# A change to a kernel

A Trainium2 kernel in Tile for eight cores. Each change is traced through the code before it is run; then its result is given, and at the end why.

## The inputs

From the reference program:

~~~python
kernel_name = 'mk_metaformer_d1_conv_nchw256_007682'
~~~

The reference program's inputs, by name, type and shape, before any split over the cores:

~~~text
x: bfloat16 [4, 256, 64, 64]
L0_conv_weight: bfloat16 [256, 256, 3, 3]
L0_conv_bias: bfloat16 [256]
L0_conv_offset_w: bfloat16 [18, 256, 3, 3]
L0_conv_offset_b: bfloat16 [18]
L0_ffn_router_w: bfloat16 [8, 256]
L0_ffn_w1: bfloat16 [8, 256, 256]
L0_ffn_b1: bfloat16 [8, 256]
L0_ffn_w2: bfloat16 [8, 256, 256]
L0_ffn_b2: bfloat16 [8, 256]
~~~

## The kernel

This version passes the check below.

~~~python
import numpy as np
import ml_dtypes
import concourse.bass as bass
import concourse.tile as tile
from concourse import mybir
from contextlib import ExitStack
F32 = mybir.dt.float32
F16 = mybir.dt.float16
BF16 = mybir.dt.bfloat16
U16 = mybir.dt.uint16
U32 = mybir.dt.uint32
I32 = mybir.dt.int32
ALU = mybir.AluOpType
ACTF = mybir.ActivationFunctionType
NT = 4
R = 8
WP = 72
E = 8
REACH = 3.0
SP = (0, 1)
C = 192
PAD = 0
M = 18 * 576
def input_shard_spec():
    return {"x": (("core_a", "core_b"), None, None, None)}
def V(ap, dims, off=0):
    return bass.AP(ap.tensor, ap.offset + off, [list(ap.ap[0])] + [list(d) for d in dims])
class K:
    def __init__(self, tc, ins, outs, es):
        self.tc, self.nc, self.ins, self.out, self.es = tc, tc.nc, ins, outs[0], es
    def constants(self):
        nc = self.nc
        tab = np.zeros((4, 32, 16, 2, 8), np.float32)
        m, r2, p8 = np.arange(16)[:, None, None], np.arange(2)[None, :, None], np.arange(8)[None, None, :]
        for g in range(4):
            for k in range(9):
                tab[g, k] = (2 * g + r2) + k // 3 - 1 - (m - 4) + 0 * p8
                tab[g, 9 + k] = p8 + 8 * (m % 2) - 4 - m // 2 + k % 3 - 1 + 0 * r2
        cen = (np.eye(256, dtype=np.float32) - 1.0 / 256).reshape(2, 128, 256).transpose(1, 0, 2)
        mk = np.zeros((128, 3), np.float32)
        mk[:, 1] = 1.0
        self.tab_d = nc.inline_tensor(tab.reshape(128, 256).astype(np.float16), "tab")
        self.cen_d = nc.inline_tensor(np.ascontiguousarray(cen).reshape(128, 512).astype(ml_dtypes.bfloat16), "cen")
        self.id16_d = nc.inline_tensor(np.eye(128, dtype=np.float16), "id16")
        self.idb_d = nc.inline_tensor(np.eye(128).astype(ml_dtypes.bfloat16), "idb")
        self.iota_d = nc.inline_tensor(np.tile(np.arange(8, dtype=np.float32), (128, 1)), "iota8")
        p, q = np.arange(128)[:, None], np.arange(128)[None, :]
        g16 = np.concatenate([p < q, np.ones((128, 128)), p % 16 == q % 16, np.tile(q % 16, (128, 1)),
                              np.tile(np.arange(96), (128, 1)), 2 * (p // 16 == np.arange(8))], 1)
        self.g16_d = nc.inline_tensor(g16.astype(np.float16), "g16")
        g32 = np.concatenate([2 * (p + 128 * np.arange(4)), np.tile(C * np.arange(8), (128, 1))], 1)
        self.g32_d = nc.inline_tensor(g32.astype(np.float32), "g32")
        i = np.arange(36)
        base = np.stack([8 * (i // 9) + (i % 9) // 3 - 1, i % 3 - 1], 1).reshape(72)
        tok = np.arange(512)
        rc = np.concatenate([tok // 64, tok % 64])
        p = np.arange(128)[:, None]
        src = np.concatenate([2 * np.arange(32)[None, :] + p // 64, p % 64], 1)
        far = np.concatenate([np.tile(base, (128, 1)), np.tile(rc, (128, 1)), src], 1)
        self.far_d = nc.inline_tensor(far.astype(np.float32), "far")
        self.top_d = nc.inline_tensor(np.tile(np.array([[0, 32]], np.float32), (128, 1)), "top")
        self.mask_d = nc.inline_tensor(mk, "hmask")
    def pools(self):
        tc, es = self.tc, self.es
        self.cst = es.enter_context(tc.sbuf_pool(name="cst", bufs=1))
        self.wk = es.enter_context(tc.sbuf_pool(name="wk", bufs=2))
        self.sp = es.enter_context(tc.sbuf_pool(name="sp", bufs=4))
        self.ps = es.enter_context(tc.psum_pool(name="ps", bufs=1))
        self.pacc = es.enter_context(tc.psum_pool(name="pacc", bufs=1))
        self.dr = es.enter_context(tc.tile_pool(name="dr", bufs=1, space=bass.MemoryType.DRAM))
    def loads(self, early):
        nc, ins, cst = self.nc, self.ins, self.cst
        pid = nc.sync.partition_id()
        half = nc.sync.snap(pid % 2)
        x = ins["x"]
        self.xr = xr = cst.tile([128, 2, 40, 64], BF16, name="xr")
        xv = x.rearrange("b (a p) h w -> p (b a) h w", p=128)
        for lo, n in ((0, 12), (12, 20)):
            nc.sync.dma_start(out=V(xr[:], [[2560, 2], [1, n * 64]], (4 + lo) * 64),
                              in_=xv[:, :, bass.ds(half * 32 + lo, n), :].rearrange("p a r w -> p a (r w)"))
        self.hm = cst.tile([128, 2], F32, name="hm")
        nc.sync.dma_start(out=self.hm[:], in_=self.mask_d[:, bass.ds(half, 2)])
        self.top = early.tile([128, 1], F32, name="top")
        nc.sync.dma_start(out=self.top[:], in_=self.top_d[:, bass.ds(half, 1)])
        self.o32 = early.tile([128, NT, 128], F32, name="o32")
        def halo(lo, at, q=nc.scalar):
            q.dma_start(out=V(xr[:], [[2560, 2], [1, 256]], at * 64),
                                in_=xv[:, :, lo:lo + 4, :].rearrange("p a r w -> p a (r w)"))
        halo(28, 0)
        self.cen = early.tile([128, 2, 256], BF16, name="cen")
        nc.scalar.dma_start(out=self.cen[:], in_=self.cen_d[:, :])
        self.idb = cst.tile([128, 128], BF16, name="idb")
        nc.scalar.dma_start(out=self.idb[:], in_=self.idb_d[:, :])
        self.own = early.tile([18, 256, 9], BF16, name="own")
        nc.scalar.dma_start(out=self.own[:], in_=ins["L0_conv_offset_w"].rearrange("o c a b -> o c (a b)"))
        halo(32, 36, nc.gpsimd)
        self.tab = early.tile([128, 16, 2, 8], F16, name="tab")
        nc.gpsimd.dma_start(out=self.tab[:], in_=self.tab_d[:, :])
        self.id16 = cst.tile([128, 128], F16, name="id16")
        nc.gpsimd.dma_start(out=self.id16[:], in_=self.id16_d[:, :])
        self.obn = cst.tile([1, 2, 9], BF16, name="obn")
        nc.gpsimd.dma_start(out=self.obn[:], in_=ins["L0_conv_offset_b"].rearrange("(u k s) -> u s k", s=2, u=1))
        self.wn = early.tile([128, 2, 256, 9], BF16, name="wn")
        wv = ins["L0_conv_weight"].rearrange("(h o) c a b -> o h c (a b)", o=128)
        for a in range(2):
            nc.gpsimd.dma_start(out=self.wn[:, a], in_=wv[:, a])
        self.onw = cst.tile([128, 128], BF16, name="onw")
        nc.vector.memset(self.onw[:], 1.0 / 256)
        self.one = cst.tile([1, 128], BF16, name="one")
        nc.vector.memset(self.one[:], 1.0)
        self.of = early.tile([128, NT, 2, WP], F16, name="of")
        nc.gpsimd.memset(self.of[:], 0.0)
        self.cT = early.tile([128, 16, 2, WP], F16, name="cT")
        for r2 in range(2):
            nc.gpsimd.tensor_copy(V(self.cT[:], [[144, 16], [8, 9], [1, 8]], r2 * WP), V(self.tab[:], [[16, 16], [0, 9], [1, 8]], r2 * 8))
    def late_loads(self):
        nc, ins, cst = self.nc, self.ins, self.cst
        self.rwn = cst.tile([8, 256], BF16, name="rwn")
        nc.gpsimd.dma_start(out=self.rwn[:], in_=ins["L0_ffn_router_w"][:, :])
        self.b1n = cst.tile([8, 256], BF16, name="b1n")
        nc.gpsimd.dma_start(out=self.b1n[:], in_=ins["L0_ffn_b1"][:, :])
        self.b2n = cst.tile([8, 256], BF16, name="b2n")
        nc.gpsimd.dma_start(out=self.b2n[:], in_=ins["L0_ffn_b2"][:, :])
        self.cbn = cst.tile([2, 128], BF16, name="cbn")
        nc.gpsimd.dma_start(out=self.cbn[:], in_=ins["L0_conv_bias"].rearrange("(a p) -> a p", p=128))
        self.g16 = cst.tile([128, 616], F16, name="g16")
        nc.gpsimd.dma_start(out=self.g16[:], in_=self.g16_d[:, :])
        self.g32 = cst.tile([128, 12], F32, name="g32")
        nc.gpsimd.dma_start(out=self.g32[:], in_=self.g32_d[:, :])
        self.iot = cst.tile([128, 8], F32, name="iot")
        nc.gpsimd.dma_start(out=self.iot[:], in_=self.iota_d[:, :])
        self.w1 = cst.tile([128, E, 2, 256], BF16, name="w1")
        nc.gpsimd.dma_start(out=self.w1[:], in_=ins["L0_ffn_w1"].rearrange("e (a p) f -> p e a f", p=128))
        self.w2 = cst.tile([128, E, 2, 256], BF16, name="w2")
        nc.gpsimd.dma_start(out=self.w2[:], in_=ins["L0_ffn_w2"].rearrange("e (a p) f -> p e a f", p=128))
    def small_weights(self):
        nc, cst, ps, idb = self.nc, self.cst, self.ps, self.idb
        self.owT = owT = cst.tile([128, 9, 2, 32], BF16, name="owT")
        nc.vector.memset(owT[:], 0.0)
        self.obT = cst.tile([1, 32], BF16, name="obT")
        nc.vector.memset(self.obT[:], 0.0)
        nc.vector.tensor_copy(self.obT[:, 0:18], self.obn[:].rearrange("u s k -> u (s k)"))
        pm = ps.tile([128, 18, 18], BF16, name="pm", tag="mi")
        for k in range(9):
            for a in range(2):
                nc.tensor.transpose(pm[:, k * 2 + a, :], V(self.own[:], [[9, 128]], (a * 128) * 9 + k), idb[0:18, 0:18])
        for a in range(2):
            nc.vector.tensor_copy(
                V(owT[:], [[64, 9], [9, 2], [1, 9]], a * 32),
                V(pm[:], [[36, 9], [1, 2], [2, 9]], a * 18))
    def other_weights(self):
        nc, cst, ps, idb = self.nc, self.cst, self.ps, self.idb
        self.rwT = cst.tile([128, 2, 8], BF16, name="rwT")
        self.b1T = cst.tile([128, 2, 8], F32, name="b1T")
        self.b2T = cst.tile([128, 2, 8], F32, name="b2T")
        self.cbT = cst.tile([128, 2], F32, name="cbT")
        pm2 = ps.tile([128, 64], BF16, name="pm2", tag="mi")
        for a in range(2):
            nc.tensor.transpose(pm2[:, a * 8:a * 8 + 8], self.rwn[:, a * 128:(a + 1) * 128], idb[0:8, 0:8])
            nc.tensor.transpose(pm2[:, 16 + a * 8:24 + a * 8], self.b1n[:, a * 128:(a + 1) * 128], idb[0:8, 0:8])
        for a in range(2):
            nc.tensor.transpose(pm2[:, 40 + a * 8:48 + a * 8], self.b2n[:, a * 128:(a + 1) * 128], idb[0:8, 0:8])
        nc.vector.tensor_copy(self.b2T[:], V(pm2[:], [[8, 2], [1, 8]], 40))
        nc.tensor.transpose(pm2[:, 32:34], self.cbn[:], idb[0:2, 0:2])
        nc.vector.tensor_copy(self.rwT[:], V(pm2[:], [[8, 2], [1, 8]]))
        nc.vector.tensor_copy(self.b1T[:], V(pm2[:], [[8, 2], [1, 8]], 16))
        nc.vector.tensor_copy(self.cbT[:], pm2[:, 32:34])
    def conv_weight(self, k):
        nc = self.nc
        if k == 0:
            self.wT = self.cst.tile([128, 9, 2, 256], BF16, name="wT")
        pw = self.ps.tile([128, 2, 256], BF16, name="pw", tag="ph")
        for a in range(2):
            for oh in range(2):
                nc.tensor.transpose(pw[:, a, oh * 128:(oh + 1) * 128],
                                    V(self.wn[:], [[9, 128]], oh * 2304 + a * 128 * 9 + k), self.idb[:])
        nc.scalar.copy(self.wT[:, k], pw[:])
    def rstd(self, pool, pvar, n, eps, masks=()):
        nc = self.nc
        v = pool.tile([128, n], F32, name="v")
        nc.vector.tensor_scalar(v[:], pvar[:], eps, None, op0=ALU.add)
        y = pool.tile([128, n], F32, name="y")
        yi = y[:].bitcast(I32)
        nc.vector.tensor_scalar(yi, v[:].bitcast(I32), 1, None, op0=ALU.logical_shift_right)
        nc.vector.tensor_scalar(yi, yi, -1.0, float(0x5F3759DF), op0=ALU.mult, op1=ALU.add)
        q = pool.tile([128, n], F32, name="q")
        for _ in range(2):
            nc.vector.tensor_tensor(q[:], y[:], y[:], op=ALU.mult)
            nc.vector.scalar_tensor_tensor(q[:], q[:], -0.5, v[:], op0=ALU.mult, op1=ALU.mult)
            nc.vector.scalar_tensor_tensor(y[:], q[:], 1.5, y[:], op0=ALU.add, op1=ALU.mult)
        for lo, msk in masks:
            nc.vector.tensor_scalar(y[:, lo:lo + 2], y[:, lo:lo + 2], msk, None, op0=ALU.mult)
        hl = pool.tile([128, 2, n], BF16, name="hl")
        nc.vector.tensor_copy(hl[:, 0], y[:])
        nc.vector.tensor_tensor(hl[:, 1], y[:], hl[:, 0], op=ALU.subtract)
        return hl
    def spread(self, hl, n, g0, tag):
        nc = self.nc
        prs = self.ps.tile([128, 512], F32, name="prs", tag=tag, bufs=2 if tag == "pp" else 1)
        for g in range(4):
            for p in range(2):
                nc.tensor.matmul(prs[:, g * 128:(g + 1) * 128], V(hl[:], [[0, 128]], p * n + g0 + g), self.idb[:],
                                 start=p == 0, stop=p == 1)
        return prs
    def variance(self, pvar, sq, g0):
        for g in range(4):
            for a in range(2):
                self.nc.tensor.matmul(pvar[:, g0 + g:g0 + g + 1], sq[:, a, g * 128:(g + 1) * 128], self.onw[:, 0:1],
                                      start=a == 0, stop=a == 1)
    def norm_begin(self, ms, early):
        nc, xr, n = self.nc, self.xr, 4 * len(ms)
        if ms[0] == 0:
            self.xn = early.tile([128, 2, 40, 64], F16, name="xn")
            self.xb = early.tile([128, 2, 8, 320], F16, name="xb")
            self.xc = {}
        pvar = None
        for i, m in enumerate(ms):
            sq = self.wk.tile([128, 2, 512], BF16, name="sq")
            if m < 2:
                pxc = self.pacc.tile([128, 2, 512], F32, name="pxc", tag="acc" if m == 0 else "py")
                half = lambda oh: pxc[:, oh]
            else:
                xc = early.tile([128, 2, 512], F16, name="xcs", bufs=3)
            for oh in range(2):
                if m >= 2:
                    ph = self.ps.tile([128, 512], F32, name="pxh", tag="pp", bufs=2)
                    half = lambda oh: ph[:]
                for a in range(2):
                    nc.tensor.matmul(half(oh), self.cen[:, a, oh * 128:(oh + 1) * 128],
                                     V(xr[:], [[1, 512]], a * 2560 + m * 512), start=a == 0, stop=a == 1)
                if m >= 2:
                    nc.scalar.copy(xc[:, oh], ph[:])
            self.xc[m] = pxc if m < 2 else xc
            nc.scalar.activation(sq[:], self.xc[m][:], ACTF.Square)
            if pvar is None:
                pvar = self.ps.tile([128, n], F32, name="pvar", tag="mi")
            self.variance(pvar, sq, 4 * i)
        return pvar
    def norm_rstd(self, ms, pvar, early):
        masks = [(0, self.hm[:, 0:1])] if 0 in ms else [(4 * ms.index(4) + 2, self.hm[:, 1:2])] if 4 in ms else []
        return self.rstd(early, pvar, 4 * len(ms), 1e-6, masks)
    def norm_end(self, ms, hl, early):
        nc, xn, xb, n = self.nc, self.xn, self.xb, 4 * len(ms)
        for i, m in enumerate(ms):
            prs = self.spread(hl, n, 4 * i, "mi" if m % 2 == 0 else "ph")
            if m < 2:
                prc = early.tile([128, 512], F32, name="prc", bufs=2)
                nc.scalar.copy(prc[:], prs[:])
                prs = prc
            nc.vector.tensor_tensor(V(xn[:], [[2560, 2], [1, 512]], m * 512), self.xc[m][:], V(prs[:], [[0, 2], [1, 512]]), op=ALU.mult)
        for m in ms:
            for a in range(2):
                nc.gpsimd.tensor_copy(V(xb[:], [[8, 8], [320, 8], [1, 8]], a * 2560 + m * 64),
                                      V(xn[:], [[64, 8], [8, 8], [1, 8]], a * 2560 + m * 512))
    def offsets(self, t):
        nc, xn = self.nc, self.xn
        po = self.ps.tile([128, 2, 64], F32, name="po", tag="mi")
        terms = [(k, a) for k in (4, 1, 7, 0, 2, 3, 5, 6, 8) for a in range(2)]
        for n, (k, a) in enumerate(terms):
            dy, dx = k // 3 - 1, k % 3 - 1
            c0, c1 = max(0, -dx), 64 - max(0, dx)
            for g in range(4):
                r0 = 4 + 8 * t + 2 * g + dy
                nc.tensor.matmul(V(po[32 * g:32 * g + 32], [[64, 2], [1, c1 - c0]], c0), self.owT[:, k, a, :],
                                 xn[:, a, r0:r0 + 2, c0 + dx:c1 + dx], start=n == 0, stop=False, skip_group_check=True)
        for g in range(4):
            nc.tensor.matmul(V(po[32 * g:32 * g + 32], [[1, 128]]), self.obT[:], self.one[:], start=False, stop=True, skip_group_check=True)
        nc.scalar.copy(V(self.of[:], [[WP, 2], [1, 64]], t * 2 * WP + 4), po[:])
        nc.scalar.copy(self.o32[:, t], V(po[:], [[1, 128]]))
    def hats(self, t, early):
        nc = self.nc
        if t == 0:
            self.hd = self.dr.tile([NT, 16, M], F16, name="hd")
        h = early.tile([128, 16, 2 * WP], F16, name="h", bufs=2)
        nc.vector.tensor_tensor(h[:], V(self.of[:], [[0, 16], [1, 2 * WP]], t * 2 * WP), V(self.cT[:], [[2 * WP, 16], [1, 2 * WP]]), op=ALU.add)
        hi = h[:].bitcast(U16)
        nc.vector.tensor_scalar(hi, hi, 0x7FFF, None, op0=ALU.bitwise_and)
        nc.vector.tensor_scalar(h[:], h[:], 1.0, 1.0, op0=ALU.min, op1=ALU.subtract)
        d = self.hd[t]
        for g in range(4):
            q = (nc.sync, nc.scalar)[g % 2] if t == 0 else nc.gpsimd
            q.dma_start(out=bass.AP(d.tensor, d.offset + 2 * g * WP, [[576, 18], [M, 16], [1, 2 * WP]]), in_=h[32 * g:32 * g + 18])
    def reach_flag(self, early):
        nc = self.nc
        ab = early.tile([128, NT * 128], F32, name="ab")
        nc.vector.tensor_scalar(ab[:].bitcast(I32), self.o32[:].rearrange("p t f -> p (t f)").bitcast(I32), 0x7FFFFFFF, None, op0=ALU.bitwise_and)
        mx = early.tile([128, 1], F32, name="mx1")
        nc.vector.reduce_max(mx[:], ab[:], axis=mybir.AxisListType.X)
        gt = early.tile([128, 1], BF16, name="gt")
        nc.vector.tensor_scalar(gt[:], mx[:], REACH, 256.0, op0=ALU.is_gt, op1=ALU.mult)
        pf = self.ps.tile([1, 1], F32, name="pf", tag="mi")
        nc.tensor.matmul(pf[:], gt[:], self.onw[:, 0:1], start=True, stop=True)
        fi = early.tile([1, 1], I32, name="fi")
        nc.vector.scalar_tensor_tensor(fi[:], V(self.S[0:1], [[1, 1]], 4), 0.0, pf[:], op0=ALU.min, op1=ALU.add)
        return fi
    def far_conv(self, flag):
        nc, tc, ps = self.nc, self.tc, self.ps
        xv = self.ins["x"].rearrange("b (a p) h w -> p (b a) (h w)", p=128)
        flag = nc.values_load(flag[0:1, 0:1], min_val=0, max_val=128)
        od = self.dr.tile([NT * 18, 512], F32, name="od")
        with tc.If(flag > 0), tc.sbuf_pool(name="far", bufs=1) as fp:
            far = fp.tile([128, 1129], F32, name="far")
            nc.gpsimd.dma_start(out=far[:], in_=self.far_d[:, :])
            do = od[:]
            for g in range(4):
                for s in range(2):
                    nc.gpsimd.dma_start(out=bass.AP(do.tensor, do.offset + s * 512 + g * 128, [[1024, 9], [18 * 512, NT], [1, 128]]),
                                        in_=self.o32[32 * g + 9 * s:32 * g + 9 * s + 9])
            xT = fp.tile([128, 32, 256], F16, name="fxT")
            vr = fp.tile([128, 32], F32, name="fvr")
            xf = fp.tile([128, 2, 128], BF16, name="xf")
            sq = fp.tile([128, 256], F32, name="fsq")
            with tc.For_i(0, 32, 1) as b:
                nc.gpsimd.dma_start(out=xf[:], in_=xv[:, :, bass.ds(b * 128, 128)])
                px = ps.tile([128, 256], F32, name="px", tag="ph")
                for a in range(2):
                    nc.tensor.matmul(px[:], xf[:, a, :], self.cen[:, a, :], start=a == 0, stop=a == 1)
                nc.scalar.activation(sq[:], px[:], ACTF.Square)
                nc.vector.reduce_sum(vr[:, bass.ds(b, 1)], sq[:], axis=mybir.AxisListType.X)
                nc.vector.tensor_copy(xT[:, bass.ds(b, 1), :].rearrange("p u c -> p (u c)"), px[:])
            nc.vector.tensor_scalar(vr[:], vr[:], 1.0 / 256, None, op0=ALU.mult)
            hl = self.rstd(fp, vr, 32, 1e-6)
            rs = fp.tile([128, 32], F32, name="frs")
            nc.vector.tensor_tensor(rs[:], hl[:, 0], hl[:, 1], op=ALU.add)
            nc.vector.tensor_tensor(xT[:], xT[:], V(rs[:], [[1, 32], [0, 256]]), op=ALU.mult)
            nc.vector.tensor_scalar(far[:, 72:584], far[:, 72:584], self.top[:], None, op0=ALU.add)
            p = fp.tile([128, 2, 512], F32, name="fp")
            h = [fp.tile([128, 512], F32, name=f"fh{i}") for i in range(2)]
            hx = fp.tile([128, 512], F16, name="fhx")
            S = fp.tile([128, 512], F16, name="fS")
            blk = fp.tile([128, 256], F16, name="blk")
            wk = fp.tile([128, 2, 256], BF16, name="fwk")
            smp = fp.tile([128, 2, 512], F16, name="fsmp")
            pa = self.acc
            pw = self.pacc.tile([128, 2, 512], F32, name="pw2", tag="py")
            def hat(dst, pos, src):
                nc.vector.tensor_scalar(h[0][:], pos, src, None, op0=ALU.subtract)
                nc.vector.tensor_scalar(h[1][:].bitcast(I32), h[0][:].bitcast(I32), 0x7FFFFFFF, None, op0=ALU.bitwise_and)
                nc.vector.tensor_scalar(dst, h[1][:], 1.0, 1.0, op0=ALU.min, op1=ALU.subtract)
            def zero(t):
                for a in range(2):
                    nc.vector.memset(t[:, a], 0.0)
            def add(dst, src):
                nc.vector.tensor_copy(h[0][:], src)
                nc.vector.tensor_tensor(dst, dst, h[0][:], op=ALU.add)
            with tc.For_i(0, NT, 1) as t:
                zero(pw)
                with tc.For_i(0, 9, 1) as k:
                    i = t * 9 + k
                    nc.gpsimd.dma_start(out=p[:], in_=od[bass.ds(i * 2, 2), :].rearrange("s f -> (s f)").partition_broadcast(128))
                    for s in range(2):
                        nc.vector.tensor_tensor(p[:, s], p[:, s], far[:, 72 + 512 * s:584 + 512 * s], op=ALU.add)
                        nc.vector.tensor_scalar(p[:, s], p[:, s], far[:, bass.ds(i * 2 + s, 1)], None, op0=ALU.add)
                    hat(hx[:], p[:, 1], far[:, 1128:1129])
                    nc.vector.tensor_copy(wk[:], self.wT[:, bass.ds(k, 1)].rearrange("p u a o -> p (u a) o"))
                    zero(pa)
                    with tc.For_i(0, 32, 1) as b:
                        hat(S[:], p[:, 0], far[:, bass.ds(b + 1096, 1)])
                        nc.vector.tensor_tensor(S[:], S[:], hx[:], op=ALU.mult)
                        nc.vector.tensor_copy(blk[:], xT[:, bass.ds(b, 1), :].rearrange("p u c -> p (u c)"))
                        for a in range(2):
                            pb = ps.tile([128, 512], F32, name="pb", tag="ph")
                            nc.tensor.matmul(pb[:], blk[:, a * 128:(a + 1) * 128], S[:], start=True, stop=True)
                            add(pa[:, a], pb[:])
                    nc.vector.tensor_copy(smp[:], pa[:])
                    for oh in range(2):
                        pb = ps.tile([128, 512], F32, name="pb", tag="ph")
                        for a in range(2):
                            nc.tensor.matmul(pb[:], wk[:, a, oh * 128:(oh + 1) * 128], smp[:, a, :], start=a == 0, stop=a == 1)
                        add(pw[:, oh], pb[:])
                xt = self.xr[:, :, bass.ds(t * 8 + 4, 8), :].rearrange("p a r w -> p a (r w)")
                nc.vector.tensor_tensor(xt, xt, pw[:], op=ALU.add)
            nc.vector.memset(self.wT[:].rearrange("p k a o -> p (k a o)"), 0.0)
            zero(self.acc)
    def blocks(self, t):
        nc = self.nc
        if t == 0:
            self.xT = self.cst.tile([128, NT, 8, 256], F16, name="xT")
        for jj in range(2):
            pt = self.ps.tile([128, 4, 256], F16, name="pt", tag="ph")
            for j4 in range(4):
                for a in range(2):
                    nc.tensor.transpose(pt[:, j4, a * 128:(a + 1) * 128],
                                        self.xb[:, a, jj * 4 + j4, 64 * t:64 * t + 128], self.id16[:])
            nc.any.tensor_copy(self.xT[:, t, jj * 4:jj * 4 + 4, :], pt[:])
    def sample(self, t, k):
        nc, sp = self.nc, self.sp
        groups = (0, 1, 3, 6) if t == 0 else (0, 3, 6)
        if k in groups:
            self.k0 = k
            n = 576 * (([*groups, 9])[groups.index(k) + 1] - k)
            self.xh = self.wk.tile([128, 2, 1728], F16, name="xh")
            self.yh = self.wk.tile([128, 1728], F16, name="yh")
            d = self.hd[t]
            for s in range(2):
                nc.sync.dma_start(out=self.xh[:, s, 0:n], in_=bass.AP(d.tensor, d.offset + s * M + (9 + k) * 576, [[0, 16], [2 * M, 8], [1, n]]))
            nc.sync.dma_start(out=self.yh[:, 0:n], in_=bass.AP(d.tensor, d.offset + k * 576, [[M, 16], [0, 8], [1, n]]))
        o = (k - self.k0) * 576
        S = sp.tile([128, 8, 9, 16], F16, name="S")
        nc.vector.tensor_tensor(V(S[:], [[16, 71], [8, 2], [1, 8]]), V(self.xh[:], [[8, 71], [1736, 2], [1, 8]], o),
                                V(self.yh[:], [[8, 71], [8, 2], [1, 8]], o), op=ALU.mult)
        self.S = S
        smp = sp.tile([128, 2, 512], F16, name="smp")
        for a in range(2):
            pp = self.ps.tile([128, 512], F32, name="pp", tag="pp", bufs=2)
            for n, j in enumerate((0, 2, 4, 6, 1, 3, 5, 7)):
                c0, c1 = max(0, 8 * j - 4), min(64, 8 * j + 12)
                nc.tensor.matmul(V(pp[:], [[64, 8], [1, c1 - c0]], c0), self.xT[:, t, j, a * 128:(a + 1) * 128],
                                 V(S[:], [[144, 8], [1, c1 - c0]], j * 16 + c0 - (8 * j - 4)),
                                 start=n == 0, stop=n == 7, skip_group_check=True)
            nc.scalar.copy(smp[:, a, :], pp[:])
        return smp
    def weigh(self, t, k, smp):
        nc = self.nc
        if k == 0:
            self.acc = self.pacc.tile([128, 2, 512], F32, name="acc", tag="acc")
        for oh in range(2):
            for a in range(2):
                nc.tensor.matmul(self.acc[:, oh, :], self.wT[:, k, a, oh * 128:(oh + 1) * 128], smp[:, a, :],
                                 start=k == 0 and a == 0, stop=k == 8 and a == 1)
    def post(self, t):
        nc, wk, ps, lt = self.nc, self.wk, self.ps, self.late
        acc = self.acc
        tt = lt.tile([128, 2, 512], F32, name="tt", bufs=4)
        tb = lt.tile([128, 2, 512], F16, name="tb")
        for a in range(2):
            nc.vector.scalar_tensor_tensor(tt[:, a, :], acc[:, a, :], self.cbT[:, a:a + 1],
                                           V(self.xr[:], [[1, 512]], a * 2560 + (4 + 8 * t) * 64),
                                           op0=ALU.add, op1=ALU.add)
        nc.vector.tensor_copy(tb[:], tt[:])
        sparse = t in SP
        if sparse:
            xin = lt.tile([128, PAD + 512, 2], F16, name="xin", bufs=2)
            lnw = V(xin[:], [[1, 2], [2, 512]], PAD * 2)
            lnc = lambda a, lo, n: V(xin[:], [[2, n]], (PAD + lo) * 2 + a)
        else:
            ln = lt.tile([128, 2, 512], F16, name="ln", bufs=2)
            lnw = ln[:]
            lnc = lambda a, lo, n: ln[:, a, lo:lo + n]
        pmean = ps.tile([128, 512], F32, name="pmean", tag="mi")
        for a in range(2):
            nc.tensor.matmul(pmean[:], self.onw[:], tb[:, a, :], start=a == 0, stop=a == 1)
        xc = lt.tile([128, 2, 512], F16, name="xc")
        nc.vector.tensor_tensor(xc[:], tt[:], V(pmean[:], [[0, 2], [1, 512]]), op=ALU.subtract)
        sq = wk.tile([128, 2, 512], BF16, name="sq")
        nc.scalar.activation(sq[:], xc[:], ACTF.Square)
        pvar = ps.tile([128, 4], F32, name="pvar", tag="mi")
        self.variance(pvar, sq, 0)
        hl = self.rstd(lt, pvar, 4, 1e-5)
        prs = self.spread(hl, 4, 0, "mi")
        nc.vector.tensor_tensor(lnw, xc[:], V(prs[:], [[0, 2], [1, 512]]), op=ALU.mult)
        nc.gpsimd.tensor_tensor(tt[:], tt[:], lnw, op=ALU.add)
        pl = ps.tile([128, 4, 8], F32, name="pl", tag="mi")
        for g in range(4):
            for a in range(2):
                nc.tensor.matmul(pl[:, g, :], lnc(a, g * 128, 128), self.rwT[:, a, :], start=a == 0, stop=a == 1)
        lg = lt.tile([128, 4, 8], F32, name="lg")
        nc.vector.tensor_copy(lg[:], pl[:])
        mx = lt.tile([128, 4, 8], F32, name="mx")
        mi = lt.tile([128, 4, 8], U32, name="mi")
        for g in range(4):
            nc.vector.max(mx[:, g, :], lg[:, g, :])
            nc.vector.max_index(mi[:, g, :], mx[:, g, :], lg[:, g, :])
        mif = lt.tile([128, 4, 2], F32, name="mif")
        nc.vector.tensor_copy(mif[:], mi[:, :, 0:2])
        dd = lt.tile([128, 4, 2], F32, name="dd")
        nc.vector.tensor_tensor(dd[:, :, 0], mx[:, :, 0], mx[:, :, 1], op=ALU.subtract)
        nc.vector.tensor_tensor(dd[:, :, 1], mx[:, :, 1], mx[:, :, 0], op=ALU.subtract)
        nc.scalar.activation(dd[:], dd[:], ACTF.Tanh, scale=0.5)
        nc.vector.tensor_scalar(dd[:], dd[:], 1.0, 0.5, op0=ALU.add, op1=ALU.mult)
        ws = lt.tile([128, 4], F32, name="ws")
        nc.vector.tensor_tensor(ws[:], dd[:, :, 0], dd[:, :, 1], op=ALU.add)
        nc.vector.tensor_scalar(ws[:], ws[:], 1e-12, None, op0=ALU.max)
        nc.vector.reciprocal(ws[:], ws[:])
        nc.vector.tensor_tensor(dd[:], dd[:], V(ws[:], [[1, 4], [0, 2]]), op=ALU.mult)
        cm = lt.tile([128, 4, 8], BF16, name="cm", bufs=4)
        oh = lt.tile([128, 2, 4, 8], F32, name="oh")
        e0 = lt.tile([128, 2, 4, 8], F32, name="e0")
        for s in range(2):
            nc.vector.tensor_tensor(oh[:, s], V(self.iot[:], [[0, 4], [1, 8]]), V(mif[:], [[2, 4], [0, 8]], s), op=ALU.is_equal)
            nc.vector.tensor_tensor(e0[:, s], oh[:, s], V(dd[:], [[2, 4], [0, 8]], s), op=ALU.mult)
        nc.vector.tensor_tensor(cm[:], e0[:, 0], e0[:, 1], op=ALU.add)
        st = dict(t=t, tt=tt, lnc=lnc, cm=cm)
        if sparse:
            self.route(st, xin, oh, mif, dd)
        else:
            self.spread_weights(st)
        return st
    def spread_weights(self, st):
        nc, ps, lt, t, cm = self.nc, self.ps, self.late, st["t"], st["cm"]
        pc = ps.tile([8, 512], BF16, name="pc", tag="mi")
        for g in range(4):
            nc.tensor.transpose(pc[:, g * 128:(g + 1) * 128], cm[:, g, :], self.idb[:])
        cmT = lt.tile([8, 512], BF16, name="cmT", bufs=3)
        nc.vector.tensor_copy(cmT[:], pc[:])
        if not hasattr(self, "cb_d"):
            self.cb_d = self.dr.tile([NT, 8, 512], BF16, name="cb_d")
        dq = nc.sync if t == NT - 1 else nc.gpsimd
        dq.dma_start(out=self.cb_d[t], in_=cmT[:])
        cb = lt.tile([128, 8, 512], BF16, name="cb", bufs=2)
        sc = self.cb_d[t]
        dq.dma_start(out=cb[:], in_=bass.AP(sc.tensor, sc.offset, [[0, 128], [1, 4096]]))
        st["cmT"], st["cb"] = cmT, cb
    def route(self, st, xin, oh, mif, dd):
        nc, ps, lt, g16 = self.nc, self.ps, self.late, self.g16
        tri, one, e16 = g16[:, 0:128], g16[:, 128:256], g16[:, 256:384]
        m = lt.tile([128, 4, 8], F16, name="m")
        nc.vector.tensor_tensor(m[:], oh[:, 0], oh[:, 1], op=ALU.add)
        first = st["t"] == SP[0]
        def bank(name):
            if first:
                return self.pacc.tile([128, 2, 512], F32, name=name, tag="py")[:]
            return ps.tile([128, 512], F32, name=name, tag="mi")[:]
        b = bank("pk")
        pk, po = V(b, [[8, 4], [1, 8]]), V(b[0:1], [[1, 1]], 256)
        nc.tensor.matmul(pk, tri, m[:], start=True, stop=False, skip_group_check=True)
        for d in range(1, 4):
            nc.tensor.matmul(V(b, [[8, 4 - d], [1, 8]], 8 * d), one, m[:, 0:4 - d], start=False, stop=d == 3, skip_group_check=True)
        pa = lt.tile([128, 4, 8], F32, name="pa2")
        nc.vector.tensor_tensor(pa[:], pk, V(self.g32[:], [[0, 4], [1, 8]], 4), op=ALU.add)
        sel = lt.tile([128, 2, 4, 8], F32, name="sel")
        nc.vector.tensor_tensor(sel[:], oh[:], V(pa[:], [[0, 2], [1, 32]]), op=ALU.mult)
        pos = lt.tile([128, 8], F32, name="pos")
        nc.vector.reduce_sum(pos[:], sel[:].rearrange("p s g e -> p (s g) e"), axis=mybir.AxisListType.X)
        rk = lt.tile([128, 2, 4], F32, name="rk")
        for s in range(2):
            nc.vector.scalar_tensor_tensor(rk[:, s], mif[:, :, s], -float(C), pos[:, s * 4:s * 4 + 4], op0=ALU.mult, op1=ALU.add)
        rm = lt.tile([128, 1], F32, name="rm")
        nc.vector.reduce_max(rm[:], rk[:].rearrange("p s g -> p (s g)"), axis=mybir.AxisListType.X)
        ov = lt.tile([128, 1], BF16, name="ov")
        nc.vector.tensor_scalar(ov[:], rm[:], float(C) - 0.5, 256.0, op0=ALU.is_gt, op1=ALU.mult)
        nc.tensor.matmul(po, ov[:], self.onw[:, 0:1], start=True, stop=True, skip_group_check=True)
        st["over"] = lt.tile([1, 1], I32, name="over", bufs=2)
        nc.vector.tensor_copy(st["over"][:], po)
        nc.vector.tensor_scalar(pos[:], pos[:], float(8 * C - 1), None, op0=ALU.min)
        pi = lt.tile([128, 3, 8], I32, name="pi")
        nc.vector.tensor_copy(pi[:, 0], pos[:])
        nc.vector.tensor_scalar(pi[:, 1], pi[:, 0], 15, None, op0=ALU.bitwise_and)
        nc.vector.tensor_scalar(pi[:, 2], pi[:, 0], 4, None, op0=ALU.logical_shift_right)
        lh = lt.tile([128, 2, 8], F32, name="lh")
        nc.vector.tensor_copy(lh[:], pi[:, 1:3])
        b = bank("pix")
        pix, pf = V(b, [[1, 96]]), V(b, [[1, 64]], 256)
        for n in range(8):
            A = lt.tile([128, 128], F16, name="A", bufs=2)
            B = lt.tile([128, 96], F16, name="B", bufs=2)
            nc.vector.tensor_scalar(A[:], g16[:, 384:512], lh[:, 0, n:n + 1], self.g32[:, n % 4:n % 4 + 1], op0=ALU.is_equal, op1=ALU.mult)
            nc.vector.tensor_scalar(B[:], g16[:, 512:608], lh[:, 1, n:n + 1], None, op0=ALU.is_equal)
            nc.tensor.matmul(pix, A[:], B[:], start=n == 0, stop=n == 7, skip_group_check=True)
        idx = lt.tile([128, 96], U16, name="idx", bufs=2)
        nc.vector.tensor_scalar(idx[:], pix, 2.0 * PAD, 2.0 * (PAD + 511), op0=ALU.add, op1=ALU.min)
        F = lt.tile([128, 8, 8], F16, name="F")
        nc.vector.tensor_tensor(F[:], V(pos[:], [[1, 8], [0, 8]]), V(g16[:], [[0, 8], [1, 8]], 608), op=ALU.mult)
        nc.tensor.matmul(pf, e16, F[:], start=True, stop=True, skip_group_check=True)
        idx2 = lt.tile([128, 64], U16, name="idx2", bufs=2)
        nc.vector.tensor_copy(idx2[:], pf)
        d16 = lt.tile([128, 4, 2], F16, name="d16")
        nc.vector.tensor_copy(d16[:], dd[:])
        wb = lt.tile([128, 2, 512, 2], F16, name="wb", bufs=2)
        for s in range(2):
            b = bank("pwb")
            for g in range(4):
                nc.tensor.matmul(V(b, [[1, 128]], g * 128), V(d16[:], [[0, 128]], g * 2 + s), self.id16[:], start=True, stop=True)
            nc.scalar.copy(wb[:, s], V(b, [[1, 512], [0, 2]]))
        st.update(xin=xin, idx=idx, idx2=idx2, wb=wb)
    def gather(self, st):
        st["xs"] = self.late.tile([128, 8 * C, 2], F16, name="xs", bufs=1)
        for c in range(3):
            self.nc.gpsimd.indirect_copy(st["xs"][:, c * 512:(c + 1) * 512], st["xin"][:], st["idx"][:, c * 32:(c + 1) * 32],
                                         i_know_this_is_slow=True)
    def few_in(self, st, e, tag):
        nc = self.nc
        if e == 0:
            st["ys"] = self.late.tile([128, 8 * C, 2], F16, name="ys", bufs=1)
        ph = V(self.ps.tile([128, 512], F32, name="ph", tag=tag, bufs=2 if tag == "pp" else 1)[:], [[C, 2], [1, C]])
        hs = V(self.sp.tile([128, 2, 512], BF16, name="hs")[:], [[C, 2], [1, C]])
        for f in range(2):
            for a in range(2):
                nc.tensor.matmul(V(ph, [[1, C]], f * C), self.w1[:, e, a, f * 128:(f + 1) * 128], V(st["xs"][:], [[2, C]], e * C * 2 + a),
                                 start=a == 0, stop=a == 1)
            nc.scalar.activation(V(hs, [[1, C]], f * C), V(ph, [[1, C]], f * C), ACTF.Gelu, bias=self.b1T[:, f, e:e + 1])
        st[e] = hs
    def few_out(self, st, e):
        nc = self.nc
        if e % 2 == 0:
            st["py"] = self.pacc.tile([128, 2, 512], F32, name="py", tag="py")
        for oh in range(2):
            o = st["py"][:, e % 2, oh * C:(oh + 1) * C]
            for f in range(2):
                nc.tensor.matmul(o, self.w2[:, e, f, oh * 128:(oh + 1) * 128], V(st[e], [[1, C]], f * C), start=f == 0, stop=f == 1)
            y = V(st["ys"][:], [[2, C]], e * C * 2 + oh)
            if oh:
                nc.scalar.activation(y, o, ACTF.Identity, bias=self.b2T[:, oh, e:e + 1])
            else:
                nc.vector.tensor_scalar(y, o, self.b2T[:, oh, e:e + 1], None, op0=ALU.add)
    def gather_back(self, st):
        st["ga"] = ga = self.late.tile([128, 2, 512, 2], F16, name="ga")
        for s in range(2):
            self.nc.gpsimd.indirect_copy(ga[:, s], st["ys"][:], st["idx2"][:, s * 32:(s + 1) * 32], i_know_this_is_slow=True)
    def merge(self, st):
        nc, ga = self.nc, st["ga"]
        nc.vector.tensor_tensor(ga[:], ga[:], st["wb"][:], op=ALU.mult)
        nc.vector.tensor_tensor(ga[:, 0], ga[:, 0], ga[:, 1], op=ALU.add)
        st["rs"] = self.late.tile([128, 2, 512], BF16, name="rs", bufs=3)
        nc.vector.tensor_tensor(st["rs"][:], st["tt"][:], V(ga[:], [[1, 2], [2, 512]]), op=ALU.add)
    def crowded(self, st, tag):
        nc, tc, ps, lt = self.nc, self.tc, self.ps, self.late
        fl = lt.tile([1, 1], I32, name="fl")
        nc.vector.scalar_tensor_tensor(fl[:], V(st["ga"][0:1], [[1, 1]]), 3.0e38, st["over"][:], op0=ALU.is_gt, op1=ALU.add)
        flag = nc.values_load(fl[0:1, 0:1], min_val=0, max_val=257)
        if not hasattr(self, "cd"):
            self.cd = self.dr.tile([8, 512], BF16, name="cd")
        cd = self.cd
        with tc.If(flag > 0):
            we = self.wk.tile([128, 2, 512], BF16, name="sq")
            hs = self.sp.tile([128, 2, 512], BF16, name="hs")
            be = lt.tile([128, 2], F32, name="be")
            cbe = lt.tile([128, 2, 512], F16, name="tb")[:, 0].bitcast(BF16)
            cmT = lt.tile([8, 512], BF16, name="cmT", bufs=3)
            py = self.pacc.tile([128, 2, 512], F32, name="pyc", tag=tag)
            tt = st["tt"]
            pc = ps.tile([8, 512], BF16, name="pc", tag="mi")
            for g in range(4):
                nc.tensor.transpose(pc[:, g * 128:(g + 1) * 128], st["cm"][:, g, :], self.idb[:])
            nc.vector.tensor_copy(cmT[:], pc[:])
            nc.gpsimd.dma_start(out=cd[:], in_=cmT[:])
            for oh in range(2):
                nc.tensor.matmul(py[:, oh, :], self.b2n[:, oh * 128:(oh + 1) * 128], cmT[:], start=True, stop=True)
            nc.vector.tensor_tensor(tt[:], tt[:], py[:], op=ALU.add)
            with tc.For_i(0, E, 1) as e:
                nc.gpsimd.dma_start(out=cbe, in_=cd[bass.ds(e, 1), :].rearrange("s f -> (s f)").partition_broadcast(128))
                nc.vector.tensor_copy(we[:, 0], self.w1[:, bass.ds(e, 1)].rearrange("p u a f -> p (u a f)"))
                nc.vector.tensor_copy(we[:, 1], self.w2[:, bass.ds(e, 1)].rearrange("p u a f -> p (u a f)"))
                nc.vector.tensor_copy(be[:], self.b1T[:, :, bass.ds(e, 1)].rearrange("p f u -> p (f u)"))
                for f in range(2):
                    ph = ps.tile([128, 512], F32, name="ph", tag="ph")
                    for a in range(2):
                        nc.tensor.matmul(ph[:], we[:, 0, a * 256 + f * 128:a * 256 + (f + 1) * 128], st["lnc"](a, 0, 512), start=a == 0, stop=a == 1)
                    nc.scalar.activation(hs[:, f, :], ph[:], ACTF.Gelu, bias=be[:, f:f + 1])
                nc.vector.tensor_tensor(hs[:], hs[:], V(cbe, [[0, 2], [1, 512]]), op=ALU.mult)
                for oh in range(2):
                    for f in range(2):
                        nc.tensor.matmul(py[:, oh, :], we[:, 1, f * 256 + oh * 128:f * 256 + (oh + 1) * 128], hs[:, f, :], start=f == 0, stop=f == 1)
                nc.vector.tensor_tensor(tt[:], tt[:], py[:], op=ALU.add)
            nc.vector.tensor_copy(st["rs"][:], tt[:])
    def expert_in(self, st, e, tag, lo=0, n=512):
        nc = self.nc
        hs = V(self.sp.tile([128, 2, 512], BF16, name="hs")[:], [[512, 2], [1, n]])
        for f in range(2):
            ph = self.ps.tile([128, n], F32, name="ph", tag=tag, bufs=2 if tag == "pp" else 1)
            for a in range(2):
                nc.tensor.matmul(ph[:], self.w1[:, e, a, f * 128:(f + 1) * 128], st["lnc"](a, lo, n), start=a == 0, stop=a == 1)
            nc.scalar.activation(hs[:, f, :], ph[:], ACTF.Gelu, bias=self.b1T[:, f, e:e + 1])
        nc.vector.tensor_tensor(hs, hs, V(st["cb"][:], [[0, 2], [1, n]], e * 512 + lo), op=ALU.mult)
        st[e] = hs
    def expert_out(self, st, e, lo=0, n=512):
        nc = self.nc
        if e == 0:
            if lo == 0:
                st["py"] = self.pacc.tile([128, 2, 512], F32, name="py", tag="py")
            for oh in range(2):
                nc.tensor.matmul(st["py"][:, oh, lo:lo + n], self.b2n[:, oh * 128:(oh + 1) * 128], st["cmT"][:, lo:lo + n],
                                 start=True, stop=False, skip_group_check=True)
        for oh in range(2):
            for f in range(2):
                nc.tensor.matmul(st["py"][:, oh, lo:lo + n], self.w2[:, e, f, oh * 128:(oh + 1) * 128], st[e][:, f, :],
                                 start=False, stop=e == E - 1 and f == 1, skip_group_check=True)
    def finish(self, t, st, lo=0, n=512):
        nc, tc = self.nc, self.tc
        if t in SP:
            rs = st["rs"]
        else:
            rs = self.late.tile([128, 2, n], BF16, name="rs" if n == 512 else "rsh", bufs=3 if n == 512 else 2)
            nc.vector.tensor_tensor(rs[:], st["tt"][:, :, lo:lo + n], st["py"][:, :, lo:lo + n], op=ALU.add)
        if lo == 0:
            self.recv = self.late.tile([128, 8192], BF16, name="recv")
        recv = V(self.recv[:], [[2 * n, 8], [n, 2], [1, n]], lo * 16)
        with tc.collective(replica_groups=[list(range(8))], shared_outs=[recv], sems=1) as cc:
            (sem,) = cc.sems
            inc = cc.remote_dma_broadcast_einops(V(self.recv[:], [[2 * n, 8], [1, 2 * n]], lo * 16), rs[:].rearrange("p a f -> p (a f)"),
                                                 remote_sem=sem, repeat="R p f -> S p R f")
            cc.wait_inc(sem, inc, acquire=[recv])
        ov = self.out.rearrange("b (a p) (h t r) w -> t b h a p (r w)", p=128, h=2, t=NT)
        for b in range(4):
            for h in range(2):
                nc.sync.dma_start(out=ov[t, b, h].rearrange("a p f -> p a f")[:, :, lo:lo + n],
                                  in_=V(self.recv[:], [[n, 2], [1, n]], lo * 16 + (2 * b + h) * 2 * n))
    def run(self):
        tc = self.tc
        self.constants()
        self.pools()
        st, moe = {}, []
        def steps(t):
            if t not in SP:
                runs = [(0, 512)] if t < NT - 1 else [(0, 256), (256, 256)]
                work = [(e, *r) for r in runs for e in range(E)]
                def out(i):
                    e, lo, n = work[i]
                    self.expert_out(st[t], e, lo, n)
                    if e == E - 1:
                        self.finish(t, st[t], lo, n)
                for i, (e, lo, n) in enumerate(work):
                    def f(tag, i=i, e=e, lo=lo, n=n):
                        self.expert_in(st[t], e, tag, lo, n)
                        if i:
                            out(i - 1)
                    yield f
                yield lambda tag: out(len(work) - 1)
                return
            for e in range(E):
                def f(tag, e=e):
                    self.few_in(st[t], e, tag)
                    if e:
                        self.few_out(st[t], e - 1)
                yield f
            def g(tag):
                self.few_out(st[t], E - 1)
                self.gather_back(st[t])
            yield g
        def slot(t, k, smp):
            i = t * 9 + k + 1
            nxt = self.sample(i // 9, i % 9) if i < 9 * NT else None
            self.weigh(t, k, smp)
            return nxt
        with tc.sbuf_pool(name="early", bufs=1) as early:
            self.loads(early)
            self.small_weights()
            near, rest = [0, 1], [2, 3, 4]
            hl = self.norm_rstd(near, self.norm_begin(near, early), early)
            self.norm_end(near, hl, early)
            self.offsets(0)
            self.hats(0, early)
            pv = self.norm_begin(rest, early)
            self.blocks(0)
            for k in range(2):
                self.conv_weight(k)
            hl = self.norm_rstd(rest, pv, early)
            smp = self.sample(0, 0)
            self.norm_end(rest, hl, early)
            self.late_loads()
            self.offsets(1)
            self.hats(1, early)
            for k in range(2, 9):
                self.conv_weight(k)
            self.blocks(1)
            for k in range(9):
                smp = slot(0, k, smp)
                if k == 0:
                    self.offsets(2)
                    self.hats(2, early)
                    self.blocks(2)
                if k == 2:
                    self.offsets(3)
                    self.hats(3, early)
                    self.blocks(3)
                if k == 7:
                    flag = self.reach_flag(early)
                    self.other_weights()
            self.far_conv(flag)
        self.late = self.es.enter_context(tc.sbuf_pool(name="late", bufs=1, reuse_waits="tile"))
        todo = {t: list(steps(t)) for t in range(NT)}
        def do(t, n=1, tag="ph"):
            for _ in range(min(n, len(todo[t]))):
                todo[t].pop(0)(tag)
        st[0] = self.post(0)
        self.gather(st[0])
        for t in range(1, NT):
            for k in range(9):
                smp = slot(t, k, smp)
                if t == 2 and 2 < k < 8:
                    do(0, 2)
                if t == 3:
                    if k == 0:
                        self.gather(st[1])
                    if 2 < k < 8:
                        do(1, 2)
                    if k == 3:
                        self.merge(st[0])
                    if k == 4:
                        self.crowded(st[0], "py")
                        self.finish(0, st[0])
            st[t] = self.post(t)
        do(2, 4, "pp")
        self.merge(st[1])
        self.crowded(st[1], "acc")
        self.finish(1, st[1])
        do(2, 9, "pp")
        do(3, 99, "pp")
def kernel(tc, ins, outs):
    with ExitStack() as es:
        K(tc, ins, outs, es).run()
~~~

## The check

Each version is built for the chip and then run in the instruction-level simulator with its race detector on. The run must end, and the outputs must be finite and agree with the reference within bounds. A version can fail by a data race, a semaphore race, a deadlock, NaN or inf, wrong values, a read of memory that it has not written, or a refusal by the build. The simulator fills memory that was never written with NaN and refuses most reads of bytes that still belong to an earlier tile. Tile gives a tile its slot at its first write; tiles of one tag take their slots in the order in which the code first writes them, while other ready work may be reordered; a deadlock over slots is found when the kernel is built. The race detector takes semaphore waits and drains, with what follows from them, as order. Queue order serves between TensorE's matmuls and transposes, except in the row-tile case below; on another engine it does not order a compute instruction's write after an earlier compute instruction's read, whatever the distance. It also counts as data races, when nothing orders them, two engines on one PSUM bank and 32-partition quadrant, reads included; two matmuls from different row tiles of one tiling mode into one bank and quadrant; and two Pool instructions in which different Q7 cores both read or both write the same 16 partitions, the cores being counted from each operand's start partition. A wait on an engine's compute instruction covers its earlier compute instructions. Most reads of SBUF or PSUM bytes last written under another tensor's name are refused, padding included.

## Change 1, to the kernel above

~~~diff
--- before.py
+++ after.py
@@ -58,6 +58,7 @@
         src = np.concatenate([2 * np.arange(32)[None, :] + p // 64, p % 64], 1)
         far = np.concatenate([np.tile(base, (128, 1)), np.tile(rc, (128, 1)), src], 1)
         self.far_d = nc.inline_tensor(far.astype(np.float32), "far")
+        self.sel_d = nc.inline_tensor(np.repeat(np.eye(8), 128, 1).astype(ml_dtypes.bfloat16), "sel")
         self.top_d = nc.inline_tensor(np.tile(np.array([[0, 32]], np.float32), (128, 1)), "top")
         self.mask_d = nc.inline_tensor(mk, "hmask")
     def pools(self):
@@ -487,20 +488,12 @@
             self.spread_weights(st)
         return st
     def spread_weights(self, st):
-        nc, ps, lt, t, cm = self.nc, self.ps, self.late, st["t"], st["cm"]
+        nc, ps, lt, cm = self.nc, self.ps, self.late, st["cm"]
         pc = ps.tile([8, 512], BF16, name="pc", tag="mi")
         for g in range(4):
             nc.tensor.transpose(pc[:, g * 128:(g + 1) * 128], cm[:, g, :], self.idb[:])
-        cmT = lt.tile([8, 512], BF16, name="cmT", bufs=3)
+        st["cmT"] = cmT = lt.tile([8, 512], BF16, name="cmT", bufs=3)
         nc.vector.tensor_copy(cmT[:], pc[:])
-        if not hasattr(self, "cb_d"):
-            self.cb_d = self.dr.tile([NT, 8, 512], BF16, name="cb_d")
-        dq = nc.sync if t == NT - 1 else nc.gpsimd
-        dq.dma_start(out=self.cb_d[t], in_=cmT[:])
-        cb = lt.tile([128, 8, 512], BF16, name="cb", bufs=2)
-        sc = self.cb_d[t]
-        dq.dma_start(out=cb[:], in_=bass.AP(sc.tensor, sc.offset, [[0, 128], [1, 4096]]))
-        st["cmT"], st["cb"] = cmT, cb
     def route(self, st, xin, oh, mif, dd):
         nc, ps, lt, g16 = self.nc, self.ps, self.late, self.g16
         tri, one, e16 = g16[:, 0:128], g16[:, 128:256], g16[:, 256:384]
@@ -599,10 +592,10 @@
             self.nc.gpsimd.indirect_copy(ga[:, s], st["ys"][:], st["idx2"][:, s * 32:(s + 1) * 32], i_know_this_is_slow=True)
     def merge(self, st):
         nc, ga = self.nc, st["ga"]
-        nc.vector.tensor_tensor(ga[:], ga[:], st["wb"][:], op=ALU.mult)
-        nc.vector.tensor_tensor(ga[:, 0], ga[:, 0], ga[:, 1], op=ALU.add)
+        nc.gpsimd.tensor_tensor(ga[:], ga[:], st["wb"][:], op=ALU.mult)
+        nc.gpsimd.tensor_tensor(ga[:, 0], ga[:, 0], ga[:, 1], op=ALU.add)
         st["rs"] = self.late.tile([128, 2, 512], BF16, name="rs", bufs=3)
-        nc.vector.tensor_tensor(st["rs"][:], st["tt"][:], V(ga[:], [[1, 2], [2, 512]]), op=ALU.add)
+        nc.gpsimd.tensor_tensor(st["rs"][:], st["tt"][:], V(ga[:], [[1, 2], [2, 512]]), op=ALU.add)
     def crowded(self, st, tag):
         nc, tc, ps, lt = self.nc, self.tc, self.ps, self.late
         fl = lt.tile([1, 1], I32, name="fl")
@@ -651,7 +644,10 @@
             for a in range(2):
                 nc.tensor.matmul(ph[:], self.w1[:, e, a, f * 128:(f + 1) * 128], st["lnc"](a, lo, n), start=a == 0, stop=a == 1)
             nc.scalar.activation(hs[:, f, :], ph[:], ACTF.Gelu, bias=self.b1T[:, f, e:e + 1])
-        nc.vector.tensor_tensor(hs, hs, V(st["cb"][:], [[0, 2], [1, n]], e * 512 + lo), op=ALU.mult)
+        if e % 2 == 0:
+            st["cb"] = self.pacc.tile([128, 2, 512], F32, name="cb", tag="acc")
+        nc.tensor.matmul(st["cb"][:, e % 2, 0:n], self.sel[:, e, :], st["cmT"][:, lo:lo + n], start=True, stop=True)
+        nc.vector.tensor_tensor(hs, hs, V(st["cb"][:], [[0, 2], [1, n]], e % 2 * 512), op=ALU.mult)
         st[e] = hs
     def expert_out(self, st, e, lo=0, n=512):
         nc = self.nc
@@ -758,6 +754,8 @@
                     self.other_weights()
             self.far_conv(flag)
         self.late = self.es.enter_context(tc.sbuf_pool(name="late", bufs=1, reuse_waits="tile"))
+        self.sel = self.late.tile([8, 8, 128], BF16, name="esel")
+        self.nc.gpsimd.dma_start(out=self.sel[:].rearrange("q e p -> q (e p)"), in_=self.sel_d[:, :])
         todo = {t: list(steps(t)) for t in range(NT)}
         def do(t, n=1, tag="ph"):
             for _ in range(min(n, len(todo[t]))):
@@ -774,14 +772,14 @@
                         self.gather(st[1])
                     if 2 < k < 8:
                         do(1, 2)
-                    if k == 3:
+                    if k == 2:
                         self.merge(st[0])
-                    if k == 4:
+                    if k == 6:
                         self.crowded(st[0], "py")
                         self.finish(0, st[0])
             st[t] = self.post(t)
-        do(2, 4, "pp")
         self.merge(st[1])
+        do(2, 6, "pp")
         self.crowded(st[1], "acc")
         self.finish(1, st[1])
         do(2, 9, "pp")
~~~

### Trace

1. The diff, hunk by hunk.
- `constants`: new inline DRAM tensor `sel`, an 8x1024 bf16 block selector.
- `spread_weights`: drops the DRAM bounce `cb_d`, its two DMAs and the SBUF tile `cb` (late, bufs 2). `cmT` stays (late, bufs 3).
- `merge`: three elementwise ops on `ga`, `wb`, `tt`, `rs` move from vector to gpsimd.
- `expert_in`: `cb` becomes a PSUM tile [128,2,512] F32, pacc tag "acc", new at each even e and filled by a K=8 matmul.
- `run`: `esel` [8,8,128] in late plus one gpsimd DMA. merge(0) moves from k=3 to k=2, crowded(0)/finish(0) from k=4 to k=6. After the loop, merge(1) comes before `do(2, 6, "pp")`, which was `do(2, 4, ...)`.

2. Selector values. `np.repeat(np.eye(8), 128, 1)` gives row q ones in columns 128q..128q+127, so `self.sel[q, e, p]` is 1 exactly for q = e. The matmul `self.sel[:, e, :]` against `st["cmT"][:, lo:lo + n]` gives out[p, j] = cmT[e, lo+j] on all 128 partitions. The old read was offset `e * 512 + lo` of a broadcast copy of cmT, hence the same number. A bf16 value times 1 plus zeros is exact in fp32.

3. Operands. K = 8 on partitions 0..7 for both, M = 128, n = 512 or 256, bf16 in, fp32 PSUM out. Half e%2 is 2048 bytes, exactly one bank, which is the limit the Trainium skill's PSUM page sets for one matmul. The vector multiply has one PSUM input (`cb`) and one SBUF input (`hs`), within the same page's limit of one PSUM tensor input. For n = 256 the read `V(st["cb"][:], [[0, 2], [1, n]], e % 2 * 512)` covers only the 256 columns just written.

4. Is `esel` written before it is read? The DMA fills all 1024 columns of 8 rows under `esel`, long before post(2); `expert_in` only runs after the loop, since `do(2, ...)` and `do(3, ...)` stand only there. Its bytes may lie on freed early space, whose reuse the pool tracks. Space: 16 KiB per partition leaves, 2 KiB comes.

5. Does "acc" collide with the convolution accumulator? The last `self.acc` is allocated at weigh(3, 0) and read last by `scalar_tensor_tensor(tt[:, a, :], acc[:, a, :], ...)` in post(3). The first cb is written after that in code order, so it takes the slot once that accumulator is released. far_conv also uses acc, but in t = 0.

6. The cb rotation by hand for t=2. Item 0 allocates cb(0), half 0; item 1 uses half 1; item 2 allocates cb(2), waiting for the multiply of e=1. That multiply needs the Gelu and matmuls of e=1, all earlier, so no cycle. Items 4, 5 use cb(4). `do(2, 6)` ends after e=5, an odd expert, so cb(4) is complete. crowded(1) then takes `pyc` on "acc", and cb(6) follows it. No cb is half used across the conditional. For t=3 there are 16 items: e = 0..7 twice, each even e takes a new tile; item 8 has e = 0 with lo = 256, so again a fresh tile. Two halves lie in different banks, so a PE write of one and a vector read of the other do not meet.

7. cmT now lives longer: t=2 reads it for e = 0..7, and e = 6, 7 come after crowded(1). Writes of the tag in order: post(2), crowded(0), post(3), crowded(1). With three slots, is there one for the fourth? post(2) and post(3) are live, but crowded(0)'s tile has its last reader inside its own If. Slots come from a free pool, so the fourth takes that one. A strict rotation would instead wait on post(2)'s tile and cycle through cb(6) behind pyc; the free-pool allocation closes this.

8. crowded(0) at k=6 takes `pyc` on tag "py". The items of t=1 run two per k: k=3 items 0,1; k=4 items 2,3; k=5 items 4,5; k=6 items 6,7. Item 7 does few_in(7) and few_out(6), which opens a py tile; few_out(7), in `g` at k=7, fills its other half. So pyc is asked for while py(6) is half used. Is this a slot cycle? few_out(7) takes no slot, depends on hs of few_in(7) and w2, and nothing in the If. The kernel before the change asked at k=4, after item 3 had opened py(2) and with few_out(3) still to come: the same parity. The shape therefore needs other ready work to be placed ahead of the waiting If unit, and that unchanged shape builds. few_out(7) here even has less before it, since no few_in(8) precedes it.

9. ga has bufs 1. gather_back(0) is at t=2, k=7 (9 items over k=3..7). merge(0) at k=2 of t=3 follows it. The last read of that ga is `V(st["ga"][0:1], [[1, 1]])` in crowded(0) at k=6. gather_back(1) is item 8, at k=7, after that read; at k=6 only items 6, 7 run. So the delayed crowded stays just early enough, and no slot wait points backwards.

10. merge on Pool. All operands are SBUF: ga, wb F16, tt F32, rs BF16; no PSUM. All start at partition 0, so each Q7 core keeps its own 16 partitions in every operand. The in-place multiply has identical input and output patterns. The GPSIMD page warns that consecutive Pool instructions are no barrier between cores; here each core reads what it itself wrote, and the dependences through ga, including against gather_back's writes, are tracked per tile with waits. The mixed-dtype form already occurs in `nc.gpsimd.tensor_tensor(tt[:], tt[:], lnw, op=ALU.add)`.

11. rs of merge(0) is then overwritten only in the If by vector, after the Pool write of the same tile; finish(0) reads it afterwards. Tag rs gets st0, st1 and finish(2): three for bufs 3. merge(1) before do(2,6) needs ga from k=7 of t=3 and wb of route(1), both present. xin, tt, cm and over for st0 have 2 or 4 buffers and outlast k=6. recv order remains 0, 1, 2, 3.

12. Removed waits: the DMA round trip through `cb_d` had only `cb` as consumer; cmT's remaining readers are matmuls that depend on the vector copy directly. `st["cmT"]` is still set for `expert_out`.

13. Weighing. No certain fault was found. The riskiest new access is the slot order around the two conditionals: "acc" between cb(4), pyc and cb(6), closed by `do(2, 6, "pp")` ending on an odd expert, and cmT's longer life, closed by crowded(0)'s freed third slot. If one of these were misjudged, a slot deadlock at build would be met first. The forecast is that the check is passed with unchanged values.

Verdict before the run: it passes the check (chance of passing: 77 in 100).

### Result

The version passed the check.

## Why change 1 passed

A near version deadlocked:

~~~text
concourse.bass_interp.DeadlockException: Deadlock detected!
Tile sel_1447 (needed by I-1448, InstTensorTensor from kernel.py::515) is waiting for a slot of tag 'sel' (without tag= or offset=, a tile's tag is its name) of pool 'late' (bufs=1); all of that tag's slots are held by sel_1347.
Tile mif_1863 (needed by I-1864, InstTensorCopy from kernel.py::466) is waiting for a slot of tag 'mif' (without tag= or offset=, a tile's tag is its name) of pool 'late' (bufs=1); all of that tag's slots are held by mif_1418.
[cut]
~~~

From that version to this one:

~~~diff
--- before.py
+++ after.py
@@ -755,5 +755,5 @@
             self.far_conv(flag)
         self.late = self.es.enter_context(tc.sbuf_pool(name="late", bufs=1, reuse_waits="tile"))
-        self.sel = self.late.tile([8, 8, 128], BF16, name="sel")
+        self.sel = self.late.tile([8, 8, 128], BF16, name="esel")
         self.nc.gpsimd.dma_start(out=self.sel[:].rearrange("q e p -> q (e p)"), in_=self.sel_d[:, :])
         todo = {t: list(steps(t)) for t in range(NT)}
~~~

The easiest place to break was the name of the new constant tile. In pool `late`, which has `bufs=1`, a tile without `tag=` takes its name as its tag. `route` already holds `sel = lt.tile([128, 2, 4, 8], F32, name="sel")` in that same pool. The selector is written once before the loop and read by one matmul in every `expert_in` up to the last item of t=3, so it holds its slot almost to the end.

This version names it `"esel"`, which gives it a tag of its own. The near version differs only in `name="sel"`. There the message shows `sel_1447` waiting for the one slot of tag `sel`, held by `sel_1347`. That is the selector: the code writes it before any `sel` of `route`, and it is not released until the last `expert_in`. That `route` cannot proceed, while the selector's release needs `expert_in` work whose `cmT` comes from a later `post`, and that `post` needs the one slot of `mif`, which the blocked `route` has still to read. The wait for `mif_1863` on `mif_1418` is likely a follow-on: `route` reads `mif` after its first use of `sel`.

The rule is in the message's own words: without `tag=` or `offset=`, a tile's tag is its name.

The other tight orders also built: `pyc` on "acc" falls between cb(4) and cb(6), after an odd expert, and merge(0) and crowded(0) keep the single `ga` slot free before gather_back(1).

On a chip. No chip run of this version is shown, and a pass in the simulator leaves that open.

The trace in hindsight. The forecast was right, but no step decided the name. Step 4 checked who writes `esel` and its space, not whether its name was free in `late`; `route` prints the other `sel`.

Step 5 holds: `self.far_conv(flag)` stands after the `for k in range(9)` loop of t=0 and before post(0), so it uses the accumulator of t=0.

Step 11 holds as well: finish(2) comes in `do(2, 9, "pp")`, and finish(3) takes its two tiles under `"rsh"`, so tag `"rs"` gets three.

Steps 7 and 8 lean on slot allocation behaviour; the result settles that the build found no cycle there. Steps 6 and 9 recount correctly.

To carry over. When a change adds a long-lived tile without `tag=` and without a `bufs=` of its own to a Tile pool with `bufs=1`, search that pool for the same name: a shared name is then a shared slot, and a holder read until the end blocks the other tile.
